# A change to a kernel

A Trainium2 kernel in raw Bass. Each change is traced through the code before it is run; then its result is given, and at the end why.

## The inputs

From the reference program:

~~~python
kernel_name = 'mk_dlrm_tower_d1_rec_r8_5e5980'
~~~

The reference program's inputs, by name, type and shape:

~~~text
r_dense_features: float32 [2048, 128]
ids: int32 [2048, 26]
tbl_0: float32 [1000, 128]
tbl_1: float32 [1250, 128]
tbl_2: float32 [12500, 128]
tbl_3: float32 [125000, 128]
tbl_4: float32 [1000, 128]
tbl_5: float32 [1000, 128]
tbl_6: float32 [12500, 128]
tbl_7: float32 [1250, 128]
tbl_8: float32 [1000, 128]
tbl_9: float32 [12500, 128]
tbl_10: float32 [12500, 128]
tbl_11: float32 [12500, 128]
tbl_12: float32 [1250, 128]
tbl_13: float32 [1000, 128]
tbl_14: float32 [12500, 128]
tbl_15: float32 [1250, 128]
tbl_16: float32 [12500, 128]
tbl_17: float32 [1000, 128]
tbl_18: float32 [12500, 128]
tbl_19: float32 [1250, 128]
tbl_20: float32 [1250, 128]
tbl_21: float32 [1250, 128]
tbl_22: float32 [1250, 128]
tbl_23: float32 [1000, 128]
tbl_24: float32 [1250, 128]
tbl_25: float32 [1000, 128]
W_top1: float32 [607, 512]
b_top1: float32 [512]
W_top2: float32 [512, 256]
b_top2: float32 [256]
W_top3: float32 [256, 1]
~~~

## The kernel

This version passes the check below. Parts that the changes do not touch are left out, as marked.

~~~python
from contextlib import ExitStack
import concourse.bass as bass
from concourse import mybir
P = 128
ALU = mybir.AluOpType
ACT = mybir.ActivationFunctionType
F32 = mybir.dt.float32
I32 = mybir.dt.int32
U32 = mybir.dt.uint32
# ... lines 10 to 16 stand in the diff
    F = len(tables)
    N = F + 1
    H1, H2 = w1.shape[1], w2.shape[1]
    M1, M2 = H1 // P, H2 // P
    PAIRS = N * (N - 1) // 2
    R = 2 * P
    ROUNDS = B // R
    assert D == P and B % (2 * R) == 0 and w1.shape[0] == 2 * D + PAIRS and N == VECTORS
    PASSES = ROUNDS // 2
# ... lines 26 to 36 left out
    NP = 32
    PAIR = 2 * N
    SLOT = 64
    assert QS * SLOT == 2 * 512 and PAIR <= SLOT
    NR = N - len(SPREAD)
    groups = [list(range(a, min(a + 4, NR))) for a in range(0, NR, 4)]
    NG = len(groups)
    X = len(SPREAD)
    V = tables[SPREAD[0] - 1].shape[0]
    KP = 125
    KH = 4
    KT = [tables[f - 1].shape[0] // KP for f in SPREAD]
    T0 = [sum(KT[:n]) for n in range(X + 1)]
    LONG, SHORT = max(KT), min(KT)
# ... lines 51 to 57 stand in the diff
    H = H0[X]
    RING = 4
    NB = 3
    LOADS = X // NB
    assert X == 9 and NG == 5 and H % RING == 0 and X % NB == 0 and LOADS % 2 == 1
    with ExitStack() as ctx:
        def sb(name, shape, dt=F32):
            return ctx.enter_context(nc.sbuf_tensor(name, shape, dt))
        def ps(name, shape):
            return ctx.enter_context(nc.psum_tensor(name, shape, F32))
        def sem(name):
            return ctx.enter_context(nc.semaphore(name))
        ident = sb("ident", [P, P])
        idx_sb = sb("idx_sb", [P, 4, NR - 1], I32)
        idx = [idx_sb[:, v] for v in range(4)]
        rows = [sb(f"rows{u}", [P, NR, D]) for u in range(2)]
        vecs = [sb(f"vecs{s}", [P, 2, P, NP]) for s in range(2)]
        inter = sb("inter", [P, JG, P])
        x_hi = sb("x_hi", [P, JG + 1, R], F32R)
        x_lo = sb("x_lo", [P, JG + 1, R], F32R)
# ... lines 78 to 82 left out
        h1_sb = sb("h1_sb", [P, M1, R])
        h2_sb = h1_sb[:, 0:M2, :]
        w_dense1, w_dense2 = [w2_sb[:, m * (M1 // 2):(m + 1) * (M1 // 2), :].rearrange("p m n -> p (m n)") for m in range(2)]
        assert (M1 // 2) * H2 == H1
        ids_sb = [sb(f"ids_sb{n}", [P, NB, R], I32) for n in range(2)]
        ids_first = w2_sb[:, 0:NB, :].bitcast(I32)
        assert H2 == R and LOADS == 3
        y_wide = sb("y_wide", [P, 2 * R])
        y_sb = y_wide[0:1].rearrange("p (r n) -> p r n", r=2)
        unread = y_wide[64:P, 0:448]
        row_of_i = [inter[:, n, 0:kt].bitcast(I32) for n, kt in enumerate((LONG, SHORT))]
# ... lines 94 to 100 stand in the diff
        onehot = [sb(f"onehot{n}", [P, KH, R], F32R) for n in range(RING)]
        W_PIECES = ((0, 2), (4, 5), (2, 4))
        FIRST_W, DENSE_W, LAST_W = range(X, X + 3)
        PIECES = [*range(X), FIRST_W, DENSE_W, LAST_W]
        N_PIECES = X + len(W_PIECES)
        SIZE = SHORT * D
        assert 8 * SIZE <= 2 * P * NP and SIZE == 2 * H1 == M1 * R and sorted(PIECES) == list(range(N_PIECES))
        def split_count(n):
            return PIECES.index(n) + 1 if n < N_PIECES else n + 1
# ... lines 110 to 124 stand in the diff
            if n == DENSE_W:
                return w_dense1
            return h1_sb[:].rearrange("p m r -> p (m r)")
        late_ps = ps("late_ps", [P, 2, 512])
        row_ps = late_ps[:, 0]
        row_of = {LONG: row_ps[:, 0:LONG], SHORT: row_ps[:, LONG:LONG + SHORT]}
# ... lines 131 to 133 left out
        mlp_ps = [ps(f"mlp_ps{m}", [P, 512])[:, 0:R] for m in range(2)]
        flat_dots_ps = dots_ps[:].rearrange("p s c -> p (s c)")
        end_ps = [turn_ps[1][:, 0:R], turn_ps[2][:, 0:R], flat_dots_ps[:, 0:R], flat_dots_ps[:, 512:512 + R]]
        assert M1 == len(end_ps)
        first_h2_sb, end_h2_sb = [rows[0][:, a:a + M2 * R // D, :].rearrange("p s d -> p (s d)").rearrange("p (m r) -> p m r", r=R)
                                  for a in (M2 * R // D, 0)]
        ident_set = sem("ident_set")
        ident_made = sem("ident_made")
        rows_counted = sem("rows_counted")
        rows_cast = sem("rows_cast")
        ids_in = [sem(f"ids_in{n}") for n in range(2)]
        ids_first_in = sem("ids_first_in")
# ... lines 146 to 152 stand in the diff
        lo_made = sem("lo_made")
        pads_zero = sem("pads_zero")
        dense_w_in = sem("dense_w_in")
        mlp_w_in = sem("mlp_w_in")
# ... lines 157 to 161 left out
        gathered = [[sem(f"gathered{u}_{k}") for k in range(NG)] for u in range(2)]
        tiles_begun = sem("tiles_begun")
        pauses_begun = sem("pauses_begun")
        pauses_made = sem("pauses_made")
# ... lines 166 to 169 left out
        onehot_used = sem("onehot_used")
        fetched = sem("fetched")
# ... lines 172 to 184 left out
        def groups_of(tiles):
            return (tiles + 2) * NG
        def static(i):
            return isinstance(i, int)
        def items_made(i, r, k=0):
            return i * (2 * X) + (r + 1) * X + k
        def halves_made(i, r, k=0):
            return i * (2 * H) + (r + 1) * H + H0[k]
        def part_buffer(k, h):
            return onehot[(H0[k] + h) % RING]
        def ids_place(r, k):
            return (r + 1 + k // NB) % 2
# ... lines 197 to 202 stand in the diff
            if k in FIRST_TURNS:
                turns.append(("rows", 0, FIRST_TURNS.index(k)))
        for n in range(ROUNDS - 1):
# ... lines 206 to 221 stand in the diff
            kind, a, k = turns[n]
            if kind == "item":
                return fetched, a * X + k + 1
            kk = a * NG + k
            return (vecs_by_dve if kk % 2 else vecs_by_act), kk // 2 + 1
        def written_out(step, last_step):
            step((0, 0), None)
            for i in range(PASSES - 1):
                step((i, 1), (i, 0))
                step((i + 1, 0), (i, 1))
            last_step(PASSES - 1)
        block = ctx.enter_context(nc.Block())
        @block.sync
        def _(sp):
            def load_idx(i, v):
                sp.dma_start(idx[v][:], ids[bass.ds(i * (4 * P) + v * P, P), :]).then_inc(idx_in[v], 16)
            def load_dense(i, v):
                u = v % 2
                sp.dma_start(rows[u][:, 0, :], dense[bass.ds(i * (4 * P) + v * P, P), :]).then_inc(dense_in[u], 16)
            def load_table(n):
                src = tables[SPREAD[n] - 1].rearrange("(p t) d -> p (t d)", t=KT[n])
                for a, b in ((0, 112), (112, KP)):
                    sp.dma_start(staged_piece(n)[a:b], src[a:b]).then_inc(staged[n], 16)
            def load_ids(i, r, n, place=None):
                r, n = r + n // LOADS, n % LOADS
                if not (static(i) and i == 0 and r == -1):
                    done = (r * LOADS + n + LOADS - 2) // LOADS - 1
                    last = (n - 2) % LOADS * NB + NB
                    sp.wait_ge(compared, halves_made(i, done) + H0[last])
                if place is None:
                    place, filled = ids_sb[ids_place(r, n * NB)], ids_in[ids_place(r, n * NB)]
                else:
                    filled = ids_first_in
                src = ids_by_round[bass.ds(i * 2 + r + 1, 1), n * NB * R:(n + 1) * NB * R]
                sp.dma_start(place[:].rearrange("p k n -> p (k n)"), src.to_broadcast([P, NB * R])).then_inc(filled, 16)
# ... lines 257 to 268 left out
            for n in range(8, X):
                sp.wait_ge(lo_made, split_count((n - 8) * 2 + 1))
                load_table(n)
            sp.dma_start(staged_piece(FIRST_W), w1_laid[:, 0:2 * H1]).then_inc(staged[FIRST_W], 16)
# ... lines 273 to 276 left out
            sp.wait_ge(compared, H)
            sp.dma_start(staged_piece(DENSE_W), w1_laid[:, 4 * H1:5 * H1]).then_inc(staged[DENSE_W], 16)
            sp.dma_start(w_dense2, w1[D + PAIRS:2 * D + PAIRS, :]).then_inc(dense_w_in, 16)
            sp.dma_start(small[:], small_laid[:, :]).then_inc(mlp_w_in, 16)
            load_ids(0, -1, 4)
            def load_last_w1():
                sp.wait_ge(lo_made, split_count(FIRST_W))
                sp.dma_start(staged_piece(LAST_W), w1_laid[:, 2 * H1:4 * H1]).then_inc(staged[LAST_W], 16)
# ... lines 285 to 298 stand in the diff
                load_idx(i + 1, v)
            def write_y(i, r):
                sp.wait_ge(y_kept, i * 2 + r + 1)
                sp.dma_start(out[bass.ds((i * 2 + r) * R, R), :].rearrange("t o -> o t"), y_sb[:, r, :]).then_inc(
                    out_written[r], 16)
            def step(now, prev):
                i, r = now
                last = now == (PASSES - 1, 0)
# ... lines 307 to 313 stand in the diff
                if not prev:
                    load_last_w1()
                refill(i, r * 2 + 1)
                if not prev:
                    load_w2()
                if not last:
# ... lines 320 to 325 left out
            for r in range(2):
                sp.sem_inc(out_written[r], 16)
            written_out(step, last_step)
            for r in range(2):
                sp.wait_ge(out_written[r], 16 + 16 * PASSES)
            for v in range(2):
                sp.wait_ge(idx_in[v], 16 * (PASSES + 1))
        @block.gpsimd
        def _(pool):
            PAUSES = NR - 1
            def pause(i, v, n):
# ... lines 337 to 343 stand in the diff
                pool.wait_ge(idx_in[v], i * 16 + 16)
                pool.wait_ge(transposed, i * (4 * NG) + groups_of(v - 1))
                pool.sem_inc(tiles_begun, 1)
                for k, group in enumerate(groups):
                    for s in group:
                        if ORDER[s] and not (static(i) and s not in gathered_of(i * 4 + v, k)):
                            f = ORDER[s]
                            nc.gpsimd.indirect_dma_start(
# ... lines 352 to 358 stand in the diff
            pool.memset(ident[:], 1.0).then_inc(ident_set, 1)
            pool.wait_ge(ident_set, 1)
            pool.affine_select(out=ident[:], in_=ident[:], compare_op=ALU.is_equal, fill=0.0, base=0,
                               pattern=[[-1, P]], channel_multiplier=1).then_inc(ident_made, 1)
            for v in range(4):
                gather_tile(0, v)
            with pool.Fori(0, PASSES - 2) as i:
                for v in range(4):
                    gather_tile(i + 1, v)
            for v in range(4):
                gather_tile(PASSES - 1, v)
        @block.tensor
        def _(pe):
            def transpose_rows(i, v, ks):
                u = v % 2
                for k in ks:
                    n_gathers = len([s for s in groups[k] if ORDER[s]])
                    group = gathered_of(i * 4 + v, k)
                    pe.wait_ge(gathered[u][k], i * (32 * n_gathers) + (v // 2 + 1) * 16 * n_gathers
                               - 16 * (len(groups[k]) - len(group)))
                    if k == 0:
                        pe.wait_ge(dense_in[u], i * 32 + (v // 2 + 1) * 16)
                    if turn_of["rows", i * 4 + v, k] >= 3:
                        pe.wait_ge(*taken(turn_of["rows", i * 4 + v, k] - 3))
                    bank = bank_of("rows", i * 4 + v, k)
                    for n, s in enumerate(group):
                        last = pe.transpose(bank[:, n * P:(n + 1) * P], rows[u][:, s, :], ident[:])
                    last.then_inc(transposed, 1)
            def dots(i, v, u, place=dots_ps):
                vs = vecs[v // 2][:, v % 2]
                first = static(i) and i == 0 and v == 0
                if u == 0:
                    end = (i * 4 + v + 1) * NG
# ... lines 392 to 410 stand in the diff
                before = halves_made(i, r, k)
                turn = turn_of["item", i * 2 + r + 1, k]
                bank = turn_ps[turn % 3][:, 0:R]
                for h, (a, n) in enumerate(PARTS[k]):
                    pe.wait_ge(compared, before + h + 1)
                    if h == 0 and turn >= 3:
                        pe.wait_ge(*taken(turn - 3))
                    for t in range(a, a + n):
                        for part in (t_hi, t_lo):
                            last = pe.matmul(bank, part[0:KP, T0[k] + t, :], part_buffer(k, h)[0:KP, t - a, :],
# ... lines 421 to 438 stand in the diff
            def layer1(i, r, *ms):
                parts = i * 8 + (r + 1) * 4
                for m in ms:
                    if m == 0:
                        pe.wait_ge(lo_made, N_PIECES)
                        pe.wait_ge(x_hi_made, parts)
                        if not (static(i) and i == 0 and r == 0):
# ... lines 446 to 448 left out
                    for at in range(3 * (JG + 1)):
# ... lines 450 to 455 left out
                        last = pe.matmul(mlp_ps[m % 2], w[:, jj, m * P:(m + 1) * P], x[:, jj, :],
                                         start=(at == 0), stop=(at == 3 * (JG + 1) - 1))
                    last.then_inc(h1_done, 1)
            def layer2(i, r, m):
                if m == 0:
                    pe.wait_ge(mlp_w_in, 32)
                    pe.wait_ge(relu1_done, i * (2 * M1) + (r + 1) * M1)
                for k in range(M1):
                    last = pe.matmul(mlp_ps[m], w2_sb[:, k, m * P:(m + 1) * P], h1_sb[:, k, :],
                                     start=(k == 0), stop=(k == M1 - 1))
                last.then_inc(h2_done, 1)
            def layer3(i, r, h2_sb=h2_sb):
                pe.wait_ge(relu2_done, i * (2 * M2) + (r + 1) * M2)
                for k in range(M2):
                    last = pe.matmul(mlp_ps[0][0:1], w3_sb[:, k:k + 1], h2_sb[:, k, :],
                                     start=(k == 0), stop=(k == M2 - 1))
                last.then_inc(y_done, 1)
            def end_of_layers(i):
                parts, before = i * 8 + 8, i * (2 * M1) + M1
                pe.wait_ge(x_hi_made, parts - 1)
                pe.wait_ge(x_lo_made, parts - 1)
                pe.wait_ge(inter_by_act, i * (4 * NA) + 3 * NA + PER_UNIT)
                pe.wait_ge(inter_by_dve, i * (4 * ND) + 3 * ND + PER_UNIT)
# ... lines 479 to 488 stand in the diff
                        else:
                            jj, w, x = at - 2 * JG, w_hi, x_lo
                        if m == 0 and at == 0:
# ... lines 492 to 494 left out
                        last = pe.matmul(end_ps[m], w[:, jj, m * P:(m + 1) * P], x[:, jj, :],
                                         start=False, stop=(at == 3 * JG - 1))
                    last.then_inc(h1_done, 1)
                pe.wait_ge(y_kept, i * 2 + 1)
                for ks in (range(M1 - 1), (M1 - 1,)):
                    for m in range(M2):
                        for k in ks:
                            pe.wait_ge(relu1_done, before + k + 1)
                            last = pe.matmul(mlp_ps[m], w2_sb[:, k, m * P:(m + 1) * P], h1_sb[:, k, :],
                                             start=(k == 0), stop=(k == M1 - 1))
                        if M1 - 1 in ks:
                            last.then_inc(h2_done, 1)
                for k in range(M2):
                    pe.wait_ge(relu2_done, i * (2 * M2) + M2 + k + 1)
                    last = pe.matmul(end_ps[0][0:1], w3_sb[:, k:k + 1], end_h2_sb[:, k, :],
                                     start=(k == 0), stop=(k == M2 - 1))
                last.then_inc(y_done, 1)
            def stay_busy(bank, n):
                for _ in range(n):
                    pe.transpose(bank[:, 0:P], ident[:], ident[:])
            pe.sem_inc(transposed, groups_of(0))
            def step(now, prev):
                i, r = now
                v = r * 2
                if prev:
                    transpose_rows(i, v, (0, 1))
                    fetch(i, r, 0)
                    transpose_rows(i, v, (2, 3, 4))
                    layer1(*prev, 0)
                else:
                    for k in range(X):
                        pe.wait_ge(lo_made, split_count(k))
                        fetch(0, -1, k)
                        if k == 1:
                            pe.wait_ge(ident_made, 1)
                        if k in FIRST_TURNS:
                            transpose_rows(i, v, (FIRST_TURNS.index(k),))
                dots(i, v, 0)
                if not prev:
                    fetch(i, r, 0)
                fetch(i, r, 1)
# ... lines 536 to 538 left out
                    transpose_rows(i, v + 1, (0, 1))
                fetch(i, r, 2)
                dots(i, v, 1)
                if prev:
# ... lines 543 to 552 stand in the diff
                dots(i, v + 1, 1)
                fetch(i, r, 6)
                if prev:
                    layer2(*prev, 1)
                fetch(i, r, 7)
                if prev:
                    layer3(*prev)
# ... lines 560 to 567 stand in the diff
                transpose_rows(i, 3, (0, 1))
                layer1(i, 0, 3)
                transpose_rows(i, 3, (2,))
                layer2(i, 0, 0)
                stay_busy(row_ps, 6)
                transpose_rows(i, 3, (3,))
                stay_busy(row_ps, 4)
# ... lines 575 to 580 stand in the diff
            a, n = groups[k][0], len(gathered_of(i * 4 + v, k))
            eng.wait_ge(transposed, groups_of(i * 4 + v) + k + 1)
            copy(vecs[v // 2][:, v % 2, :, a:a + n],
                 bank_of("rows", i * 4 + v, k)[:, 0:n * P].rearrange("p (f b) -> p b f", f=n)).then_inc(done, 1)
        def products_of(q, a, n, place=dots_ps):
            o = q % 2 * N
            return place[q * 32:q * 32 + N, :, o + a:o + a + n].rearrange("p s j -> p j s")
        def inter_of(u, q, g, a, n):
            return inter[g * 32:g * 32 + N, a:a + n, u * (Q * QS) + q * QS:u * (Q * QS) + (q + 1) * QS]
# ... lines 590 to 592 left out
        def _(act):
            def copy_fetched(i, r, *ks):
                for k in ks:
                    act.wait_ge(onehot_used, halves_made(i, r, k) + len(PARTS[k]))
# ... lines 597 to 604 stand in the diff
                    act.wait_ge(dense_w_sum, 1)
                nc.scalar.copy(piece(n, True), staged_piece(n)).then_inc(hi_made, 1)
            def show(n):
                act.wait_ge(hi_made, split_count(n))
                if n:
                    act.wait_ge(lo_made, split_count(n - 1))
                nc.scalar.copy(shown(n), piece(n, True).bitcast(F32)).then_inc(hi_shown, 1)
            def take_vectors(i, v, *ks):
                for k in ks:
                    assert ((i * 4 + v) * NG + k) % 2 == 0
                    copy_vecs(act, nc.scalar.copy, i, v, k, vecs_by_act)
            def zero_pads(s):
                nc.scalar.copy(vecs[s][:, :, :, N:], inter[:, 0:2, :].rearrange("p t (b o) -> p t b o", o=1).to_broadcast(
                    [P, 2, P, NP - N])).then_inc(pads_zero, 1)
            def take_products(i, v, u, place=dots_ps):
                if u == 0 and not (static(i) and i == 0 and v == 0):
                    act.wait_ge(x_lo_made, i * 8 + v * 2)
                for q in range(Q):
                    act.wait_ge(dots_done, i * (8 * UNITS) + v * 2 * UNITS + u * 2 + q // 2 + 1)
                    for g in range(Q):
                        nc.scalar.copy(inter_of(u, q, g, 0, count[g]),
                                       products_of(q, g * JG, count[g], place)).then_inc(inter_by_act, 1)
            def split_dense(i, v):
                mine = slice((v % 2) * P, (v % 2 + 1) * P)
                nc.scalar.copy(x_hi[:, JG, mine].rearrange("p (h two s) -> p h two s", two=2, s=QS),
                               in_turn(vecs[v // 2][:, v % 2, :, 0])).then_inc(x_hi_made, 1)
            def split_input(i, v, dense_too=True):
# ... lines 632 to 636 left out
                nc.scalar.copy(x_hi[:, 0:JG, mine], inter[:]).then_inc(x_hi_made, 1)
            def rectify1(i, r, *ms):
                for m in ms:
                    if m == 0:
                        act.wait_ge(mlp_w_in, 32)
# ... lines 642 to 651 stand in the diff
                    nc.scalar.activation(h2_sb[:, m, :], mlp_ps[m], ACT.Relu,
                                         bias=b2_sb[:, m:m + 1]).then_inc(relu2_done, 1)
            def step(now, prev):
                i, r = now
                v = r * 2
                if prev:
                    take_vectors(i, v, 0)
                    copy_fetched(i, r, 0)
                    take_vectors(i, v, 2, 4)
                    rectify1(*prev, 0)
                else:
                    split(0)
                    show(0)
                    split(1)
                    show(1)
                    split(2)
                    act.wait_ge(pads_zero, 1)
                    zero_pads(0)
                    for n in range(X):
                        copy_fetched(0, -1, n)
                        if n + 3 < X:
                            split(n + 3)
                        if n + 2 < SHORTS:
                            show(n + 2)
                        if n in FIRST_TURNS[::2]:
                            take_vectors(i, v, FIRST_TURNS.index(n))
                    act.wait_ge(lo_made, split_count(X - 1))
# ... lines 679 to 681 left out
                if not prev:
                    copy_fetched(i, r, 0)
                copy_fetched(i, r, 1)
                if prev:
                    rectify1(*prev, 1)
                else:
                    split(FIRST_W)
                    take_vectors(i, v + 1, 1)
                copy_fetched(i, r, 2)
                take_products(i, v, 1)
                if prev:
                    take_vectors(i, v + 1, 1)
                    rectify1(*prev, 2, 3)
                else:
                    split(DENSE_W)
# ... lines 697 to 706 stand in the diff
                    rectify2(*prev, 0, 1)
                else:
                    split(LAST_W)
                split_input(i, v + 1)
# ... lines 711 to 718 stand in the diff
                take_vectors(i, 3, 1)
                rectify1(i, 0, 3)
                split_input(i, 2)
                act.wait_ge(*taken(turn_of["rows", i * 4 + 3, 0]))
                split_dense(i, 3)
# ... lines 724 to 731 stand in the diff
                for m in range(M2):
                    act.wait_ge(h2_done, i * (2 * M2) + M2 + m + 1)
                    nc.scalar.activation(end_h2_sb[:, m, :], mlp_ps[m], ACT.Relu,
                                         bias=b2_sb[:, m:m + 1]).then_inc(relu2_done, 1)
            written_out(step, last_step)
        @block.vector
        def _(dve):
            def compare(i, r, k, first=0, last=None):
                r, k = r + k // X, k % X
                before = halves_made(i, r, k)
                for h, (a, n) in list(enumerate(PARTS[k]))[first:last]:
                    home = ids_sb[ids_place(r, k)][0:KP, k % NB, :]
                    if r < 0 and k >= (LOADS - 1) * NB:
                        home = ids_first[0:KP, k % NB, :]
                        if h == 0:
                            dve.wait_ge(ids_first_in, 16)
                    elif h == 0:
                        dve.wait_ge(ids_in[ids_place(r, k)], ids_count(i, r, k))
                    if not (static(before) and before + h < RING):
                        dve.wait_ge(onehot_used, before + h - RING + 1)
                    dve.tensor_tensor(
                        part_buffer(k, h)[0:KP, 0:n],
# ... lines 754 to 767 stand in the diff
            for n, kt in enumerate((LONG, SHORT)):
                dve.tensor_copy(row_of[kt], row_of_i[n]).then_inc(rows_cast, 1)
            dve.wait_ge(rows_cast, 2)
            def split(n):
                if n < SHORTS:
                    dve.wait_ge(hi_shown, n + 1)
                else:
                    dve.wait_ge(hi_made, split_count(n))
                dve.tensor_tensor(piece(n, False), staged_piece(n),
                                  shown(n) if n < SHORTS else piece(n, True).bitcast(F32),
                                  ALU.subtract).then_inc(lo_made, 1)
# ... lines 779 to 797 left out
            def take_vectors(i, v, *ks):
                for k in ks:
                    assert ((i * 4 + v) * NG + k) % 2 == 1
                    copy_vecs(dve, dve.tensor_copy, i, v, k, vecs_by_dve)
            def merge_products(i, v, u, place=dots_ps):
                for q in range(Q):
                    dve.wait_ge(inter_by_act, i * (4 * NA) + v * NA + u * PER_UNIT + (q + 1) * Q)
                    dve.sem_inc(quadrants_begun, 1)
                    for g, (c, n) in enumerate(merged):
                        a = c - g * JG
                        dve.copy_predicated(
                            inter_of(u, q, g, a, n),
                            mask[g * 32:g * 32 + N, a:a + n].rearrange("p (j s) -> p j s", s=1).to_broadcast([N, n, QS]),
                            products_of(q, c + SECOND, n, place)).then_inc(inter_by_dve, 1)
            def split_dense(i, v):
# ... lines 813 to 815 left out
                dve.tensor_tensor(turned[1], in_turn(vecs[v // 2][:, v % 2, :, 0]), turned[0].bitcast(F32),
# ... lines 817 to 824 left out
            def keep_y(i, r, bank=mlp_ps[0]):
# ... lines 826 to 828 left out
                dve.tensor_copy(in_turn(y_sb[:, r, :]),
                                bank[0:1].rearrange("p (h two s) -> p h two s", two=2, s=QS)).then_inc(y_kept, 1)
            def step(now, prev):
                i, r = now
                v = r * 2
                if prev:
                    take_vectors(i, v, 1, 3)
                    compare(i, r, 1)
                    compare(i, r, 2)
                else:
                    compare(0, -1, 0)
                    compare(0, -1, 1)
                    split(0)
                    make_mask()
                    for k in range(1, X):
                        split(k)
                        if k + 1 < X:
                            compare(0, -1, k + 1)
# ... lines 847 to 849 left out
                    compare(i, r, 0)
                    compare(i, r, 1)
                merge_products(i, v, 0)
                if not prev:
                    compare(i, r, 2)
# ... lines 855 to 860 stand in the diff
                if prev:
                    take_vectors(i, v + 1, 0)
                else:
                    split(DENSE_W)
                take_vectors(i, v + 1, 2)
                split_input(i, v)
# ... lines 867 to 873 stand in the diff
                compare(i, r, 7)
                merge_products(i, v + 1, 1)
                compare(i, r, 8)
                split_input(i, v + 1)
# ... lines 878 to 890 stand in the diff
                split_input(i, 2)
                split_dense(i, 3)
                take_vectors(i, 3, 4)
                merge_products(i, 3, 0)
# ... lines 895 to 900 left out
INPUTS = ["r_dense_features", "ids", *TABLES, "W_top1", "b_top1", "W_top2", "b_top2", "W_top3"]
def columns_of_pairs():
# ... lines 903 to 909 left out
    assert len({frozenset(p) for p in ((i, j) for (i, _), j in pairs.items())}) == len(pairs) == 351
    return pairs
def lay_out_w1(w1):
    import numpy as np
    n, d = VECTORS, 128
    laid = np.zeros((128, 5, w1.shape[1]), w1.dtype)
    for (i, c), j in columns_of_pairs().items():
        g, jj = divmod(c, 4)
        a, b = sorted((ORDER[i], ORDER[j]))
        laid[32 * g + i, jj] = w1[d + a * n - a * (a + 1) // 2 + b - a - 1]
    laid[:, 4] = w1[:d]
    return laid.reshape(128, -1)
def kernel(**inputs):
# ... lines 923 to 925 left out
    nc = bacc.Bacc("TRN2", target_bir_lowering=False, num_devices=1, dynamic_dma_scratch_size=2048)
    given = {name: np.ascontiguousarray(inputs[name]) for name in INPUTS}
    given["W_top1_laid"] = lay_out_w1(given["W_top1"])
    given["small_laid"] = np.concatenate([given[name].reshape(-1, 128).T for name in ("b_top1", "b_top2", "W_top3")], axis=1)
# ... lines 930 to 936 stand in the diff
    for name, a in given.items():
        arrays[f"in_{name}"] = a
        aps[name] = nc.dram_tensor(f"in_{name}", a.shape, mybir.dt.from_np(a.dtype), kind="ExternalInput").ap()
    batch = aps["r_dense_features"].shape[0]
    out = nc.dram_tensor("out", (batch, 1), F32, kind="ExternalOutput").ap()
    dlrm_tower(nc, aps["r_dense_features"], aps["ids"], aps["ids_by_round"], aps["ids_added"], [aps[t] for t in TABLES], aps["W_top1"],
# ... lines 943 to 945 left out
~~~

## The check

Each version is built for the chip and then run in the instruction-level simulator with its race detector on. The run must end, and the outputs must be finite and agree with the reference within bounds. A version can fail by a data race, a semaphore race, a deadlock, NaN or inf, wrong values, a read of memory that it has not written, or a refusal by the build. The simulator fills memory that was never written with NaN and refuses most reads of bytes that still belong to an earlier tile.

## Change 1, to the kernel above

~~~diff
--- before.py
+++ after.py
@@ -10,7 +10,7 @@
 F32R = mybir.dt.float32r
 VECTORS = 27
 SPREAD = (1, 5, 6, 9, 14, 18, 24, 26, 2)
-ADDED = 25
+ADDED = (22, 25)
 ORDER = [f for f in range(VECTORS) if f not in SPREAD] + list(SPREAD)
 def dlrm_tower(nc, dense, ids, ids_by_round, ids_added, tables, w1, w1_laid, w2, small_laid, out):
     B, D = dense.shape
@@ -51,7 +51,7 @@
     SHORTS = KT.index(LONG)
     assert all(tables[f - 1].shape[0] == KP * KT[n] for n, f in enumerate(SPREAD))
     PARTS = [{8: ((0, 4), (4, 4)), 10: ((0, 3), (3, 3), (6, 2), (8, 2))}[kt] for kt in KT]
-    assert ORDER[NR - 1] == ADDED and tables[ADDED - 1].shape[0] == KP * LONG
+    assert all(tables[f - 1].shape[0] == KP * LONG for f in ADDED) and len(ADDED) * LONG <= T0[3] and LONG <= T0[2]
     ADDED_PARTS = PARTS[KT.index(LONG)]
     LAST_TILES = (2 * ROUNDS - 2, 2 * ROUNDS - 1)
     H0 = [sum(len(p) for p in PARTS[:n]) for n in range(X + 1)]
@@ -94,7 +94,7 @@
         mask_i = inter[:, 2, 0:JG].bitcast(I32)
         mask_f = inter[:, 3, 0:JG]
         t_hi = sb("t_hi", [P, T0[X], D], F32R)
-        with nc.sbuf_tensor("t_added", [P, LONG * D], F32) as t_added:
+        with nc.sbuf_tensor("t_added", [P, len(ADDED) * LONG * D], F32) as t_added:
             pass
         t_lo = sb("t_lo", [P, T0[X], D], F32R)
         mask = sb("mask", [P, JG], I32)
@@ -110,15 +110,16 @@
         def shown(n):
             return dots_ps[0:KP].rearrange("p s c -> p (s c)")
         def piece(n, hi):
-            if n == N_PIECES:
-                return (t_hi if hi else t_lo)[0:KP, 0:LONG].rearrange("p t d -> p (t d)")
+            if n >= N_PIECES:
+                e = n - N_PIECES
+                return (t_hi if hi else t_lo)[0:KP, e * LONG:(e + 1) * LONG].rearrange("p t d -> p (t d)")
             if n < X:
                 return (t_hi if hi else t_lo)[0:KP, T0[n]:T0[n + 1]].rearrange("p t d -> p (t d)")
             a, b = W_PIECES[n - X]
             return (w_hi if hi else w_lo)[:, a:b, :].rearrange("p j n -> p (j n)")
         def staged_piece(n):
-            if n == N_PIECES:
-                return t_added[0:KP]
+            if n >= N_PIECES:
+                return t_added[0:KP, (n - N_PIECES) * LONG * D:(n - N_PIECES + 1) * LONG * D]
             if n < X:
                 at = (n if n < 8 else (n - 8) * 2) * SIZE
                 return vecs[1][:].rearrange("p t b n -> p (t b n)")[0:KP, at:at + KT[n] * D]
@@ -146,7 +147,7 @@
         mask_begun = sem("mask_begun")
         mask_steps = sem("mask_steps")
         staged = [sem(f"staged{n}") for n in range(N_PIECES)]
-        added_in = sem("added_in")
+        added_in = [sem(f"added_in{e}") for e in range(len(ADDED))]
         ids_added_in = sem("ids_added_in")
         hi_made = sem("hi_made")
         hi_shown = sem("hi_shown")
@@ -197,6 +198,9 @@
         def ids_count(i, r, k):
             before = (r + 1) * LOADS + k // NB
             return i * (LOADS * 16) + (before // 2 + 1 - (before > LOADS - 1 and before % 2 == 0)) * 16
+        FROM = 3
+        def soon(i, r):
+            return i * 2 + r >= FROM
         turns = []
         for k in range(X):
             turns.append(("item", 0, k))
@@ -206,16 +210,19 @@
             if n:
                 turns += [("rows", 2 * n, 0), ("rows", 2 * n, 1), ("item", n + 1, 0)]
                 turns += [("rows", 2 * n, k) for k in range(2, NG)]
-                turns += [("item", n + 1, 1), ("item", n + 1, 2), *(("rows", 2 * n + 1, k) for k in range(NG))]
+                turns += [("item", n + 1, 1), ("item", n + 1, 2), ("rows", 2 * n + 1, 0), ("rows", 2 * n + 1, 1)]
+                if n >= FROM:
+                    turns += [("item", n + 1, 3), ("item", n + 1, 4)]
+                turns += [("rows", 2 * n + 1, k) for k in range(2, NG)]
             else:
                 turns += [("item", 1, 0), ("item", 1, 1), ("rows", 1, 0), ("rows", 1, 1), ("item", 1, 2)]
                 turns += [("rows", 1, k) for k in range(2, NG)]
-            turns += [("item", n + 1, k) for k in range(3, X)]
-        turns += [("rows", 2 * ROUNDS - 2, k) for k in range(NG)] + [("item", ROUNDS - 1, X)] + [("rows", 2 * ROUNDS - 1, k) for k in range(NG)]
+            turns += [("item", n + 1, k) for k in range(5 if n >= FROM else 3, X)]
+        turns += [("rows", 2 * ROUNDS - 2, k) for k in range(NG)] + [("item", ROUNDS - 1, X + e) for e in range(len(ADDED))] + [("rows", 2 * ROUNDS - 1, k) for k in range(NG)]
         turn_of = {turn: n for n, turn in enumerate(turns)}
-        assert len(turn_of) == len(turns) == ROUNDS * (X + 2 * NG) + 1
+        assert len(turn_of) == len(turns) == ROUNDS * (X + 2 * NG) + len(ADDED)
         def gathered_of(tile, k):
-            return [s for s in groups[k] if tile not in LAST_TILES or ORDER[s] != ADDED]
+            return [s for s in groups[k] if tile not in LAST_TILES or ORDER[s] not in ADDED]
         def bank_of(*turn):
             return turn_ps[turn_of[turn] % 3]
         def taken(n):
@@ -285,14 +292,15 @@
             def load_w2():
                 sp.wait_ge(lo_made, split_count(DENSE_W))
                 sp.dma_start(w2_sb[:], w2.rearrange("(m p) n -> p m n", p=P)).then_inc(mlp_w_in, 16)
-            def load_added(i):
-                sp.wait_ge(onehot_used, halves_made(i, 0, 2))
-                src = tables[ADDED - 1].rearrange("(p t) d -> p (t d)", t=LONG)
+            def load_added(i, e):
+                sp.wait_ge(onehot_used, halves_made(i, 0, 2 + e))
+                src = tables[ADDED[e] - 1].rearrange("(p t) d -> p (t d)", t=LONG)
                 for a, b in ((0, 112), (112, KP)):
-                    sp.dma_start(t_added[a:b], src[a:b]).then_inc(added_in, 16)
+                    sp.dma_start(t_added[a:b, e * LONG * D:(e + 1) * LONG * D], src[a:b]).then_inc(added_in[e], 16)
             def load_ids_added(i):
                 sp.wait_ge(compared, halves_made(i, 0) + H0[2 * NB])
-                sp.dma_start(ids_sb[ids_place(1, 0)][0:KP, 0, :], ids_added[:, :].to_broadcast([KP, R])).then_inc(ids_added_in, 16)
+                sp.dma_start(ids_sb[ids_place(1, 0)][:, 0:len(ADDED), :].rearrange("p k n -> p (k n)"),
+                             ids_added[:, :].to_broadcast([P, len(ADDED) * R])).then_inc(ids_added_in, 16)
             def refill(i, v):
                 sp.wait_ge(transposed, i * (4 * NG) + groups_of(v + 1))
                 load_dense(*((i, v + 2) if v < 2 else (i + 1, v - 2)))
@@ -307,7 +315,8 @@
                 load_ids(i, r, 2)
                 refill(i, r * 2)
                 if last:
-                    load_added(i)
+                    load_added(i, 0)
+                    load_added(i, 1)
                     load_ids_added(i)
                 else:
                     load_ids(i, r, 3)
@@ -337,7 +346,7 @@
                 if static(i) and i == 0 and v == 0 and n == 0:
                     pool.wait_ge(ident_made, 1)
                 else:
-                    pool.wait_ge(pauses_made, i * (4 * PAUSES) + v * PAUSES + n - (static(i) and i * 4 + v == LAST_TILES[1]))
+                    pool.wait_ge(pauses_made, i * (4 * PAUSES) + v * PAUSES + n - (len(ADDED) if static(i) and i * 4 + v == LAST_TILES[1] else 0))
                 pool.sem_inc(pauses_begun, 1)
                 pool.memset(unread, 0.0).then_inc(pauses_made, 1)
             def gather_tile(i, v):
@@ -352,7 +361,8 @@
                                 out=rows[v % 2][:, s, :], out_offset=None, in_=tables[f - 1][:, :],
                                 in_offset=bass.IndirectOffsetOnAxis(ap=idx[v][:, s - 1:s].bitcast(U32), axis=0),
                             ).then_inc(gathered[v % 2][k], 16)
-                            pause(i, v, s - 1)
+                            left_out = len([f for f in ORDER[:s] if static(i) and i * 4 + v in LAST_TILES and f in ADDED])
+                            pause(i, v, s - 1 - left_out)
             for n, kt in enumerate((LONG, SHORT)):
                 pool.iota(row_of_i[n], pattern=[[1, kt]], base=0, channel_multiplier=kt).then_inc(rows_counted, 1)
             pool.iota(mask_i, pattern=[[-1, JG]], base=0, channel_multiplier=1).then_inc(mask_begun, 1)
@@ -392,19 +402,19 @@
                     pe.wait_ge(vecs_by_act, (end + 1) // 2)
                     pe.wait_ge(vecs_by_dve, end // 2)
                     if v % 2 == 0:
-                        pe.wait_ge(fetched, items_made(i, v // 2) + (i * 4 + v in LAST_TILES))
+                        pe.wait_ge(fetched, items_made(i, v // 2) + (len(ADDED) if i * 4 + v in LAST_TILES else 0))
                     if first:
                         pe.wait_ge(pads_zero, 2)
                 if place is last_dots_ps:
-                    pe.wait_ge(fetched, items_made(i, v // 2) + 1)
+                    pe.wait_ge(fetched, items_made(i, v // 2) + len(ADDED))
                 elif not (first and u == 0):
                     pe.wait_ge(inter_by_act, i * (4 * NA) + v * NA + u * PER_UNIT)
                     pe.wait_ge(inter_by_dve, i * (4 * ND) + v * ND + u * PER_UNIT)
                 for h in range(2):
                     for n in range(QS):
                         b = u * UNITS * 2 * QS + h * 2 * QS + n * 2
-                        last = pe.matmul(place[h * 64:h * 64 + 64, n, 0:PAIR],
-                                         vs[:, b:b + 2, :].rearrange("p b f -> p (b f)"), vs[:, b:b + 2, 0:N],
+                        last = pe.matmul(place[h * 64:h * 64 + NP + N, n, 0:PAIR],
+                                         vs.rearrange("p b f -> p (b f)")[:, b * NP:b * NP + NP + N], vs[:, b:b + 2, 0:N],
                                          start=True, stop=True)
                     last.then_inc(dots_done, 1)
             def fetch(i, r, k):
@@ -421,18 +431,18 @@
                                              start=(t == 0 and part is t_hi),
                                              stop=(t == KT[k] - 1 and part is t_lo))
                     last.then_inc(onehot_used, 1)
-            def fetch_added(i):
-                before = halves_made(i, 1)
-                turn = turn_of["item", ROUNDS - 1, X]
+            def fetch_added(i, e):
+                before = halves_made(i, 1) + e * len(ADDED_PARTS)
+                turn = turn_of["item", ROUNDS - 1, X + e]
                 bank = turn_ps[turn % 3][:, 0:R]
-                pe.wait_ge(lo_made, split_count(N_PIECES))
+                pe.wait_ge(lo_made, split_count(N_PIECES + e))
                 for h, (a, n) in enumerate(ADDED_PARTS):
                     pe.wait_ge(compared, before + h + 1)
                     if h == 0:
                         pe.wait_ge(*taken(turn - 3))
                     for t in range(a, a + n):
                         for part in (t_hi, t_lo):
-                            last = pe.matmul(bank, part[0:KP, t, :], onehot[(before + h) % RING][0:KP, t - a, :],
+                            last = pe.matmul(bank, part[0:KP, e * LONG + t, :], onehot[(before + h) % RING][0:KP, t - a, :],
                                              start=(t == 0 and part is t_hi),
                                              stop=(t == LONG - 1 and part is t_lo))
                     last.then_inc(onehot_used, 1)
@@ -479,10 +489,8 @@
                 for m in range(M1):
                     for n, (w, x) in enumerate(((w_hi, x_hi), (w_lo, x_hi), (w_hi, x_lo))):
                         pe.matmul(end_ps[m], w[:, JG, m * P:(m + 1) * P], x[:, JG, :], start=(n == 0), stop=False)
-                layer2(i, 0, 1)
+                layer3(i, 0, first_h2_sb)
                 for m in range(M1):
-                    if m == 1:
-                        layer3(i, 0, first_h2_sb)
                     for at in range(3 * JG):
                         if at < 2 * JG:
                             jj, w, x = at // 2, (w_hi, w_lo)[at % 2], x_hi
@@ -543,10 +551,15 @@
                     transpose_rows(i, v + 1, (0, 1))
                     layer1(*prev, 2)
                     layer1(*prev, 3)
+                if soon(i, r):
+                    fetch(i, r, 3)
+                    fetch(i, r, 4)
                 transpose_rows(i, v + 1, (2, 3, 4))
-                fetch(i, r, 3)
+                if not soon(i, r):
+                    fetch(i, r, 3)
                 dots(i, v + 1, 0)
-                fetch(i, r, 4)
+                if not soon(i, r):
+                    fetch(i, r, 4)
                 if prev:
                     layer2(*prev, 0)
                 fetch(i, r, 5)
@@ -560,8 +573,9 @@
                 fetch(i, r, 8)
             def last_step(i):
                 transpose_rows(i, 2, range(NG))
-                fetch_added(i)
+                fetch_added(i, 0)
                 layer1(i, 0, 0)
+                fetch_added(i, 1)
                 dots(i, 2, 0)
                 layer1(i, 0, 1, 2)
                 dots(i, 2, 1)
@@ -575,6 +589,7 @@
                 transpose_rows(i, 3, (4,))
                 dots(i, 3, 0)
                 dots(i, 3, 1, last_dots_ps)
+                layer2(i, 0, 1)
                 end_of_layers(i)
             written_out(step, last_step)
         def copy_vecs(eng, copy, i, v, k, done):
@@ -597,8 +612,8 @@
                     nc.scalar.copy(vecs[(r + 1) % 2][:, :, :, NR + k],
                                    bank_of("item", i * 2 + r + 1, k)[:, 0:R].rearrange("p (t b) -> p t b", t=2)).then_inc(fetched, 1)
             def split(n):
-                if n == N_PIECES:
-                    act.wait_ge(added_in, 32)
+                if n >= N_PIECES:
+                    act.wait_ge(added_in[n - N_PIECES], 32)
                 else:
                     act.wait_ge(staged[n], 32 if n < X else 16)
                 if n == DENSE_W:
@@ -642,10 +657,10 @@
                     act.wait_ge(h1_done, i * (2 * M1) + r * M1 + m + 1)
                     nc.scalar.activation(h1_sb[:, m, :], mlp_ps[m % 2], ACT.Relu,
                                          bias=b1_sb[:, m:m + 1]).then_inc(relu1_done, 1)
-            def copy_added(i):
-                act.wait_ge(onehot_used, halves_made(i, 1) + len(ADDED_PARTS))
-                nc.scalar.copy(vecs[1][:, :, :, NR - 1],
-                               bank_of("item", ROUNDS - 1, X)[:, 0:R].rearrange("p (t b) -> p t b", t=2)).then_inc(fetched, 1)
+            def copy_added(i, e):
+                act.wait_ge(onehot_used, halves_made(i, 1) + (e + 1) * len(ADDED_PARTS))
+                nc.scalar.copy(vecs[1][:, :, :, ORDER.index(ADDED[e])],
+                               bank_of("item", ROUNDS - 1, X + e)[:, 0:R].rearrange("p (t b) -> p t b", t=2)).then_inc(fetched, 1)
             def rectify2(i, r, *ms, h2_sb=h2_sb):
                 for m in ms:
                     act.wait_ge(h2_done, i * (2 * M2) + r * M2 + M2)
@@ -697,10 +712,17 @@
                 if now == (PASSES - 1, 0):
                     split(N_PIECES)
                 split_input(i, v)
+                if now == (PASSES - 1, 0):
+                    split(N_PIECES + 1)
+                if soon(i, r):
+                    copy_fetched(i, r, 3, 4)
                 take_vectors(i, v + 1, 3)
-                copy_fetched(i, r, 3)
+                if not soon(i, r):
+                    copy_fetched(i, r, 3)
                 take_products(i, v + 1, 0)
-                copy_fetched(i, r, 4, 5)
+                if not soon(i, r):
+                    copy_fetched(i, r, 4)
+                copy_fetched(i, r, 5)
                 take_products(i, v + 1, 1)
                 copy_fetched(i, r, 6)
                 if prev:
@@ -711,8 +733,9 @@
                 copy_fetched(i, r, 7, 8)
             def last_step(i):
                 take_vectors(i, 2, 0, 2, 4)
-                copy_added(i)
+                copy_added(i, 0)
                 rectify1(i, 0, 0)
+                copy_added(i, 1)
                 take_products(i, 2, 0)
                 rectify1(i, 0, 1, 2)
                 take_products(i, 2, 1)
@@ -724,8 +747,8 @@
                 take_vectors(i, 3, 3)
                 take_products(i, 3, 0)
                 take_products(i, 3, 1, last_dots_ps)
+                rectify2(i, 0, 0, 1, h2_sb=first_h2_sb)
                 split_input(i, 3, False)
-                rectify2(i, 0, 0, 1, h2_sb=first_h2_sb)
                 for m in range(M1):
                     act.wait_ge(h1_done, i * (2 * M1) + M1 + m + 1)
                     nc.scalar.activation(h1_sb[:, m, :], end_ps[m], ACT.Relu, bias=b1_sb[:, m:m + 1]).then_inc(relu1_done, 1)
@@ -754,14 +777,14 @@
                         home.rearrange("p (o r) -> p o r", o=1).to_broadcast([KP, n, R]),
                         row_of[KT[k]][0:KP, a:a + n].rearrange("p (t o) -> p t o", o=1).to_broadcast([KP, n, R]),
                         ALU.is_equal).then_inc(compared, 1)
-            def compare_added(i):
-                before = halves_made(i, 1)
+            def compare_added(i, e):
+                before = halves_made(i, 1) + e * len(ADDED_PARTS)
                 dve.wait_ge(ids_added_in, 16)
                 for h, (a, n) in enumerate(ADDED_PARTS):
                     dve.wait_ge(onehot_used, before + h - RING + 1)
                     dve.tensor_tensor(
                         onehot[(before + h) % RING][0:KP, 0:n],
-                        ids_sb[ids_place(1, 0)][0:KP, 0:1, :].to_broadcast([KP, n, R]),
+                        ids_sb[ids_place(1, 0)][0:KP, e:e + 1, :].to_broadcast([KP, n, R]),
                         row_of[LONG][0:KP, a:a + n].rearrange("p (t o) -> p t o", o=1).to_broadcast([KP, n, R]),
                         ALU.is_equal).then_inc(compared, 1)
             dve.wait_ge(rows_counted, 2)
@@ -855,6 +878,8 @@
                     take_vectors(i, v + 1, 0)
                     split(FIRST_W)
                 compare(i, r, 3)
+                if soon(i, r):
+                    compare(i, r, 4)
                 if not prev:
                     sum_dense_weights()
                 merge_products(i, v, 1)
@@ -867,7 +892,10 @@
                 if now == (PASSES - 1, 0):
                     split(N_PIECES)
                 take_vectors(i, v + 1, 4)
-                compare(i, r, 4)
+                if now == (PASSES - 1, 0):
+                    split(N_PIECES + 1)
+                if not soon(i, r):
+                    compare(i, r, 4)
                 compare(i, r, 5)
                 merge_products(i, v + 1, 0)
                 compare(i, r, 6)
@@ -878,13 +906,14 @@
                 if not prev:
                     split(LAST_W)
                 if now == (PASSES - 1, 0):
-                    compare_added(i)
+                    compare_added(i, 0)
                 else:
                     compare(i, r, 9)
                 if prev:
                     keep_y(*prev)
             def last_step(i):
                 take_vectors(i, 2, 1, 3)
+                compare_added(i, 1)
                 merge_products(i, 2, 0)
                 merge_products(i, 2, 1)
                 take_vectors(i, 3, 0, 2)
@@ -930,7 +959,7 @@
     ids = given["ids"]
     given["ids"] = np.concatenate([ids, ids[:256]])[:, [f - 1 for f in ORDER[1:VECTORS - len(SPREAD)]]]
     by_item = ids[:, [f - 1 for f in SPREAD]]
-    given["ids_added"] = ids[-256:, ADDED - 1].reshape(1, 256)
+    given["ids_added"] = ids[-256:, [f - 1 for f in ADDED]].T.reshape(1, -1)
     given["ids_by_round"] = by_item.reshape(-1, 256, len(SPREAD)).transpose(0, 2, 1).reshape(-1, len(SPREAD) * 256)
     given = {name: np.ascontiguousarray(a) for name, a in given.items()}
     arrays, aps = {}, {}
~~~

### Trace

1. Hunks in order.
- `ADDED = (22, 25)` becomes a tuple; asserts bound the tile counts.
- `t_added` doubles its columns; `piece`/`staged_piece` index by `e`; `added_in` becomes two semaphores.
- `FROM`, `soon` and `turns` reorder PSUM turns for items 3 and 4; two added turns follow.
- `load_added`/`load_ids_added` take two tables and a 512-wide id row.
- `pause` and `gather_tile` recount pauses.
- `dots` narrows the stationary operand to 59 columns and changes the `fetched` waits.
- `fetch_added`, `copy_added` and `compare_added` take `e`.
- `layer2(i, 0, 1)`, `layer3` and `rectify2` move.
- `split(N_PIECES + 1)` is added on ACT and DVE; the host lays out `ids_added`.

2. Column places. ORDER without SPREAD is 0,3,4,7,8,10,11,12,13,15,16,17,19,20,21,22,23,25, so NR=18, 22 sits at s=15 and 25 at s=17. Groups are 0-3, 4-7, 8-11, 12-15, 16-17. Each left-out s is the last of its group, so `gathered_of` gives [12,13,14] and [16], and `copy_vecs` with `a:a + n` stays contiguous. `copy_added` writes `ORDER.index(ADDED[e])`, 15 and 17, in `vecs[1]`, which holds tiles v=2,3 of the last pass. Bytes are disjoint from the group copies.

3. Gather counts. Group 3 has 4 gathers per tile and one is missing in each of the two last tiles, but these have different u. The wait subtracts `16 * (len(groups[k]) - len(group))` = 16 once per u. Exact.

4. Pauses, PAUSES=17. In tile v=2 of the last pass, s=1..14 give n=0..13. At s=16, `left_out` is 1, so n=14, with 14 pauses made in that tile before it. The tile makes 15. Tile 3 starts from `v * PAUSES` minus 2 = 49 = 17+17+15. Inside `Fori`, `static(i) and` short-circuits the new list. The counts close.

5. Do the turns match PE order? For n>=3: items 1,2, rows' 0,1, items 3,4, rows' 2,3,4, items 5 onward. PE runs `fetch(i, r, 2)`, dots, `transpose_rows(i, v + 1, (0, 1))`, layer1, fetch 3, fetch 4, then (2, 3, 4). They agree, and `soon(i, r)` uses the same n = i*2+r. Other rounds keep the old order.

6. Could the new order deadlock? Item 4's bank was last rows' 0, taken on DVE by `take_vectors(i, v + 1, 0)`, which stands after `compare(i, r, 4)` and `merge_products(i, v, 1)`. Compare 4 waits `onehot_used` for parts four back. With two-part items that is item 2, fetched before `dots(i, v, 1)`; with longer items at most item 3, whose bank follows item 2 and whose PE predecessors need, besides Pool's gathers and SP's dense load, only ACT work and merge unit 0. The merge needs ACT `take_products(i, v, 1)`, ahead of its `copy_fetched(i, r, 3, 4)`. Rows' 2 needs rows' 1, taken earlier on ACT; rows' 3 and 4 need items 3 and 4 copied, and ACT copies them before `take_vectors(i, v + 1, 3)`. Item 5 needs rows' 2, which DVE takes without needing item 5. No cycle. The ids for k=4 are in the load already awaited at k=3.

7. Does `t_added` trample live data? It is released at once, so `t_lo` takes the same base and these bytes are t_lo tiles 0-19. Piece e uses tiles e*10..e*10+9 in both, so the subtraction is element for element in place. Tiles 0-9 belong to items 0 and 1; `halves_made(i, 0, 2)` waits for both. Tiles 10-19 lie inside items 1 and 2 under the assert `<= T0[3]`; `halves_made(i, 0, 3)` covers them. That base counts the final fetch round. `t_hi` is written only after `added_in[e]` reaches 32, hence after those same reads. Each semaphore counts only its own two DMAs to their full total, as the Trainium skill's DMA page requires of a completion wait. There is no peak growth, since `t_lo` is larger.

8. Split order: `split_count(12)` = 13 and `split_count(13)` = 14. ACT and DVE both run e=0 before e=1. ACT's second split waits for a DMA that needs fetch 2 only; PE is past it without ACT's later work. DVE's `take_vectors(i, v + 1, 4)` before its second split needs items 3/4 copied on ACT, behind ACT's split, not behind DVE's. Clear.

9. Ids. `ids_place(1, 0)` = 0; the last user in that round is items 3-5, and `H0[2 * NB]` waits for those compares. The source is (1, 512), two rows of 256; destination `[:, 0:2, :]` flattens to 512. `e:e + 1` picks the right table.

10. Added fetches. `before` for e=1 is 4 further, and RING=4 with H%4==0, so parts reuse slots after `onehot_used` shows e=0's use. Turns: rows 0-4 of tile 2, X, X+1. X+1 follows rows 3, which DVE takes before `compare_added(i, 1)`. `taken` gives ROUNDS*9+1 and +2, matching two ACT increments. Dots wait items plus 2. PE's order of added 0, layer1 0, added 1 matches ACT's copy, rectify, copy.

11. `row_of` lives in `row_ps`, which `stay_busy(row_ps, 6)` overwrites. Is `compare_added(i, 1)` still reading then? `fetch_added(i, 1)` waits `compared` through its fourth part, and it precedes `stay_busy` on PE. Ordered.

12. Narrow dots: columns `b * NP` to +59 cover vector one with its five zero pads, then 27 of vector two; output partitions h*64..h*64+58. `products_of` reads partitions q*32..q*32+26, so 59-63 are unread. Start partitions 0 and 64 agree with the TensorE page's tile positions. Later `end_ps` use begins with start=True.

13. Moved layers. `layer2(i, 0, 1)` writes `mlp_ps[1]`; layer2 m=0 already waited for all M1 relus, so the bank has been read. ACT `rectify2` waits for both h2 increments, then writes `first_h2_sb`, rows[0] slots 4-7, whose tile 2 transposes precede on PE. PE waits in `end_of_layers` ask `x_hi_made` parts-1, which excludes ACT's `split_input(i, 3, False)` now behind rectify2. `layer3` therefore does not need that split and finishes before the final x waits. Its overwrite of `mlp_ps[0]` follows `relu2_done`. End-phase h1 writes follow later PE increments. The placement of `keep_y(i, 0)` is left out, but either side of DVE's split works, as its layer3 does not depend on that split.

14. Forecast: no fault was found. The riskiest access is the second table's load into live `t_lo` tiles, closed by `sp.wait_ge(onehot_used, halves_made(i, 0, 2 + e))`. The remaining doubt is table 22's row count, which the assert requires to be KP*LONG. The version should pass.

Verdict before the run: it passes the check (chance of passing: 88 in 100).

### Result

The version passed the check.

## Why change 1 passed

A near version deadlocked:

~~~text
DeadlockException: Deadlock detected!
simulate(): machine quiescent with 19 timeline(s) still parked — deadlock:
  core 0 I-1515: parked on SemWait { wait: SyncWait { sync_type: semaphore, id: 152, ant_name: Some("transposed"), wait_mode: sem_ge_imm, wait_value: Some(80), wait_reg: None }, receive_overhead_ns: 8 }
  core 0 I-186: parked on SemWait { wait: SyncWait { sync_type: semaphore, id: 155, ant_name: Some("compared"), wait_mode: sem_ge_imm, wait_value: Some(152), wait_reg: None }, receive_overhead_ns: 0 }
[cut]
~~~

From that version to this one:

~~~diff
--- before.py
+++ after.py
@@ -317,6 +317,6 @@
                 if last:
                     load_added(i, 0)
+                    load_added(i, 1)
                     load_ids_added(i)
-                    load_added(i, 1)
                 else:
                     load_ids(i, r, 3)
~~~

The tightest place is the last pass's SP queue, where SP obeys each `wait_ge` in order. `load_ids_added` waits for `compared` to reach `halves_made(i, 0) + H0[2 * NB]`, that is, until DVE has compared items 0 to 5.

DVE runs `split(N_PIECES + 1)` before `compare(i, r, 5)`. That split waits on `hi_made`, which ACT raises only after `act.wait_ge(added_in[n - N_PIECES], 32)`. Table 1 must therefore be requested before SP sits on item 5. The line `load_added(i, 1)` ahead of `load_ids_added(i)` does this, since its own wait needs only the fetches of items 0 to 2.

The near version swapped these two lines. SP then waited for compare 5, and ACT for `added_in[1]`, a load that SP had not yet issued. Behind ACT's split stands `copy_fetched(i, r, 3, 4)`, so PE could not transpose the tile's groups 3 and 4, and DVE stopped at `take_vectors(i, v + 1, 4)`, just ahead of its own split and of compare 5. The message reports the deadlock and one park on `compared` at 152. That is likely SP in `load_ids_added`; the message names no engine. The park on `transposed` at 80 fits two waits of the last pass: DVE's in `take_vectors(i, v + 1, 4)`, which is part of the ring, and Pool's at the head of the last `gather_tile`, which is downstream. The printed lines do not tell which one it is.

The deciding rule comes from the code: a load must not stand behind a wait that is satisfied only by work which comes after that load's own consumer. The simulator pass settles nothing about the chip.

The trace in hindsight. Step 8 came nearest: it placed ACT's second split behind a DMA but did not trace the SP queue in front of that DMA, and no step weighed `load_added(i, 1)` against `load_ids_added(i)`. The right outcome therefore rests on an incomplete deadlock check.

Step 8's "needs fetch 2 only" holds but was not shown: the load also stands behind the waits of `load_ids(i, r, 2)`, `refill(i, r * 2)` and `load_added(i, 0)`, and all of these are met by the time PE has finished fetch 2, since PE transposes the tile's rows and waits for the compares of items 0 to 2 before that.

Step 14 ranked the write into live `t_lo` tiles as riskiest. It is closed as stated, but the near version failed elsewhere.

The pass settles the doubt on table 22's row count, since the assert held. Step 13's placement of `keep_y(i, 0)` rested on left-out lines.

To carry over. When a new DMA is added to an in-order queue and its consumer is inserted into another engine's program, check that no wait ahead of the DMA on that queue needs work which the other engine does after that consumer.
